# A change to a kernel

A Trainium2 kernel in raw Bass. Each change is traced through the code before it is run; then its result is given, and at the end why.

## The inputs

From the reference program:

~~~python
kernel_name = 'mk_seq_postln_d1_jaxref_r4_5f6fe2'
~~~

The reference program's inputs, by name, type and shape:

~~~text
L0_attn_x: float32 [2, 2048, 256]
L0_attn_Wq: float32 [256, 1024]
L0_attn_Wk: float32 [256, 1024]
L0_attn_Wv: float32 [256, 1024]
L0_attn_Wproj: float32 [1024, 256]
L0_attn_q_rms_w: float32 [64]
L0_attn_k_rms_w: float32 [64]
L0_attn_omega: float32 [16]
L0_attn_u: float32 [16, 64]
L0_ffn_w1_w: float32 [1024, 256]
L0_ffn_w1_s: float32 [1024]
L0_ffn_w2_w: float32 [1024, 256]
L0_ffn_w2_s: float32 [1024]
L0_ffn_h1_w: float32 [1024, 1024]
L0_ffn_h1_s: float32 [1024]
L0_ffn_h2_w: float32 [1024, 1024]
L0_ffn_h2_s: float32 [1024]
L0_ffn_w3_w: float32 [256, 1024]
L0_ffn_w3_s: float32 [256]
~~~

## The kernel

This version passes the check below. Parts that the changes do not touch are left out, as marked.

~~~python
import concourse.bass as bass
from concourse import mybir
from contextlib import ExitStack
F32 = mybir.dt.float32
F32R = mybir.dt.float32r
I32 = mybir.dt.int32
ACT = mybir.ActivationFunctionType
ALU = mybir.AluOpType
AX = mybir.AxisListType
B, T, C = 2, 2048, 256
H, D = 16, 64
HID = 1024
P = 128
TT = T // P
KC = C // P
QB = 512
NQB = T // QB
# ... lines 18 to 20 left out
CB = 4 * D
CV = CB + 2
WCOLS = CV + 2 * D
NBIAS = 4
R_BIAS, R_SHIFT = D, 96
VCOLS = D + 2
HEADS = B * H
PAIRS = HEADS // 2
UNITS = [(qb, kt) for qb in range(NQB) for kt in range(TQ * (qb + 1))]
MAXES = [(qt, kc) for qt in range(TT) for kc in range(qt // TQ + 1)]
NU, NM = len(UNITS), len(MAXES)
LAG, LAG_LO = 2, 4
IDENT_MADE = 2
GP_CONSTANTS = 8 + H + 5 + 14
E_RING, HI_RING, LO_RING, Q_RING = 3, 4, 3, 3
HT = TT // 2
# ... lines 37 to 45 stand in the diff
    return sum(1 for qt, _ in MAXES if qt // TQ <= qb)
def mode_of(v):
    qb, kt = UNITS[v]
    if kt - TQ * qb >= TQ // 2:
        return "F"
    return "F" if kt < TQ * qb and kt % TQ == TQ - 1 else "P"
MODES = [mode_of(v) for v in range(NU)]
def count_of(modes, u):
    n, v = divmod(u, NU)
    return n * sum(m in modes for m in MODES) + sum(m in modes for m in MODES[:v])
def attention_steps():
    extra = []
    def at(when, *step):
        extra.append((when, len(extra), step))
    for j in range(NXT):
# ... lines 61 to 68 stand in the diff
        at(t0 - 2.05, "weights", p)
        for t in range(TT):
            at(t0 - 1.68 + 0.038 * t, "project", p, t)
        for i in range(4):
            at(t0 - 1.36 + 0.06 * i, "square", p, i)
            at(t0 - 1.28 + 0.06 * i, "sum", p, i)
            at(t0 - 1.07 + 0.04 * i, "square", p, i + 4)
            at(t0 - 1.00 + 0.04 * i, "sum", p, i + 4)
        for i in range(ROOT_PARTS):
            at(t0 - 0.84 + 0.01 * i, "root", p, i)
        at(t0 - 0.78, "gate a", p)
        at(t0 - 0.75, "gate exp", p)
        for i in range(8):
            at(t0 - 0.77 + 0.025 * i, "norm", p, i)
        for i in range(GATE_PARTS):
            at(t0 - 0.72 + 0.02 * i, "gate b", p, i)
        for s in range(2):
            n = 2 * p + s
            first = t0 - 0.46 if s == 0 else t0 + 0.015
            at(first, "bias", n)
            for i in range(5):
                at((t0 - 0.89 if s == 0 else t0 + 0.10) + 0.04 * i, "values in", n, i)
            turns = [first + 0.005 + 0.066 * i for i in range(NTURN)]
            for i, when in enumerate(turns):
                at(when, "turn", n, i)
            start, end = (turns[0] + 0.07, t0 + 0.28) if s == 0 else (t0 + 0.29, t0 + 1.29)
            for v, (qt, kc) in enumerate(MAXES):
                qb = qt // TQ
                when = max(start + (end - start) * v / (NM - 1), turns[qb] + 0.07)
                at(when, "max", n, v)
                if v + 1 == maxes_to(qb):
                    at(when + 0.001, "most", n, qb)
                    at(when + 0.002, "shift", n, qb)
    extra.sort()
    steps, done, twice, turned = [], 0, 0, set()
    def extras(until):
        while extra and extra[0][0] <= until:
            step = extra.pop(0)[2]
            steps.append(step)
            if step[0] == "turn":
                turned.add(step)
    extras(0.0)
    length = [min(TQ, TQ * (qb + 1) - kt) for qb, kt in UNITS]
    for u in range(HEADS * NU + LAG_LO):
# ... lines 113 to 139 left out
        extras(done / sum(length))
    steps += [("sums", HEADS - 1), ("sums out", HEADS - 1)]
    assert not extra
    return steps
def attention(nc, x, wq, wk, wv, q_rms_w, k_rms_w, omega, u, yt_dram, recip_dram, rows_dram):
    ctx = ExitStack()
    with ctx:
        def sb(name, shape, dt=F32):
            return ctx.enter_context(nc.sbuf_tensor(name, shape, dt))
# ... lines 149 to 161 left out
        wg = sb("wg", [P, KC, H])
        raw = sb("raw", [P, TT, WCOLS])
        sq = sb("sq", [P, 4, HT, D])
        v_main = [sb(f"v_main{i}", [P, TT, VCOLS], F32R) for i in range(2)]
        v_rest = [sb(f"v_rest{i}", [P, TT, VCOLS], F32R) for i in range(2)]
        v_full = [sb(f"v_full{i}", [P, NQB, TQ // 2, VCOLS]) for i in range(2)]
# ... lines 168 to 173 left out
        bias = [sb(f"bias{i}", [P, TT, NQB]) for i in range(2)]
        away = sb("away", [P, TT, NQB])
        key_no = sb("key_no", [P, TT])
        e_all = sb("e_all", [P, E_RING, QB])
        e_hi = sb("e_hi", [P, HI_RING, QB], F32R)
        e_lo = sb("e_lo", [P, LO_RING, QB], F32R)
        y_out = sb("y_out", [D + 1, 2, QB])
# ... lines 181 to 190 stand in the diff
        kq_lo = [sb(f"kq_lo{i}", [P, QB], F32R) for i in range(2)]
        maxes = sb("maxes", [P, TT, NQB])
        neg_max = [sb(f"neg_max{i}", [P, SQ], F32R) for i in range(2)]
        shift_rows = [sb(f"shift_rows{i}", [P, SQ]) for i in range(2)]
        omega_eff = sb("omega_eff", [P, H])
        slopes = sb("slopes", [P, H])
        u_norm = sb("u_norm", [P, 2, H])
        half = sb("half", [P, H])
# ... lines 199 to 204 left out
        x_first = [raw[:].rearrange("p t c -> p (t c)")[:, (2 + 2 * i) * H * D:(4 + 2 * i) * H * D].rearrange("p (j t c) -> p j t c", t=2, c=C)
# ... lines 206 to 208 left out
        wk_all = raw[:].rearrange("p t c -> p (t c)")[:, 0:2 * H * D].rearrange("p (k h d) -> p k h d", k=KC, d=D)
        ps_s = [pb(f"ps_s{i}") for i in range(2)]
        ps_m = [pb(f"ps_m{i}") for i in range(2)]
# ... lines 212 to 217 left out
        s_cv = sem("s_cv")
        s_ce = sem("s_ce")
        s_pw = sem("s_pw")
        s_const = sem("s_const")
# ... lines 222 to 234 left out
        root = sem("root")
        gate = sem("gate")
        gate_e = sem("gate_e")
        normed = sem("normed")
# ... lines 239 to 257 left out
        lo_by = {"P": sem("lo_by_gp"), "D": sem("lo_by_dve")}
        pv_hi = sem("pv_hi")
        pv_lo = sem("pv_lo")
        y_done = sem("y_done")
        sums_in = [sem(f"sums_in{i}") for i in range(2)]
        sums_done = sem("sums_done")
# ... lines 264 to 272 stand in the diff
        def k_cols(s):
            return s * 2 * D
        def q_cols(s):
            return s * 2 * D + D
        logits = raw[:, :, CB:CV].rearrange("p t s -> p s t")
        def turned(eng, n, qb):
            i = NTURN * n + qb
            eng.wait_ge(hi_dup[i % 2], 48 * (i // 2 + 1))
        def first_bank(j):
            return (ps_p, ps_v[0], ps_v[1], ps_t)[j % 4]
        def work_bank(step):
            return (ps_p, ps_t)[work_no[step] % 2]
        def work_free(eng, step):
            if work_no[step] < 2:
                return
            kind, a, b = works[work_no[step] - 2]
            if kind == "x":
                eng.wait_ge(xt_done, NXT * a + b + 1)
            if kind == "project":
# ... lines 292 to 297 stand in the diff
            eng.wait_ge(lo_by[m], count_of(m, u_) + 1)
        def take_rest(eng, on, n, v):
            u_ = NU * n + v
            qb, kt = UNITS[v]
            off = max(0, kt - TQ * qb) * P
            i = count_of("PD", u_)
            eng.wait_ge(hi_done, i + 1)
            eng.wait_ge(ex_done, u_ + 1)
            if i >= LO_RING:
                eng.wait_ge(pv_lo, i + 1 - LO_RING)
            on.tensor_tensor(e_lo[:, i % LO_RING, off:QB], e_all[:, u_ % E_RING, off:QB],
                             e_hi[:, i % HI_RING, off:QB].bitcast(F32), ALU.subtract).then_inc(lo_by[MODES[v]], 1)
        block = ctx.enter_context(nc.Block())
        @block.sync
        def _(sp):
            sp.dma_start(rms_in[:, 0, :], k_rms_w.partition_broadcast(P)).then_inc(s_par, 16)
            sp.dma_start(omega_eff[:], omega.partition_broadcast(P)).then_inc(s_par, 16)
# ... lines 315 to 317 left out
            for step in steps:
                if step[0] == "x in":
                    b, j = step[1:]
                    if b == 0:
                        rows = slice(j * T // 2, (j + 1) * T // 2)
                        sp.dma_start(x_first[j].rearrange("p j t c -> p (j t) c"), x[rows, :].rearrange("(a p) c -> p a c", p=P)).then_inc(xb_in[j], 16)
# ... lines 324 to 330 left out
                if step[0] == "load":
                    p = step[1]
                    cols = slice(p % (H // 2) * 2 * D, (p % (H // 2) + 1) * 2 * D)
# ... lines 334 to 336 left out
                    for s in range(2):
                        head = p % (H // 2) * 2 + s
                        for c, w in ((k_cols(s), wk), (q_cols(s), wq)):
                            sp.dma_start(w_in[:, :, c:c + D], w[:, head * D:(head + 1) * D].rearrange("(k p) c -> p k c", p=P)).then_inc(w_load, 16)
                if step[0] == "gate b" and step[2] == GATE_PARTS - 1:
                    p = step[1]
                    sp.wait_ge(gate, GATE * (p + 1))
# ... lines 344 to 349 left out
                if step[0] == "turn":
# ... lines 351 to 356 left out
                    if qb == 0:
                        sp.wait_ge(rows_out, 16 * (P // SQ) * (n // 2 + 1))
                        sp.dma_start(k_ext[s][R_BIAS:R_BIAS + NBIAS, :].bitcast(F32), rows_dram[:, s * TT:(s + 1) * TT, :, :].rearrange("c r a j -> c (r a j)")).then_inc(rows_in[s], 16)
# ... lines 360 to 363 left out
                if step[0] == "twice":
# ... lines 365 to 368 left out
                    if grp >= Q_RING:
                        sp.wait_ge(st_full, units_before(*divmod(grp - Q_RING, NQB)))
# ... lines 371 to 385 left out
                if step[0] == "sums":
                    n = step[1]
                    for i in range(2):
                        sp.wait_ge(y_out_done[i], 16 * NQB // 2 * (n + 1))
# ... lines 390 to 397 left out
        def _(gp):
            made = [0]
            def link(ins):
                made[0] += 1
                ins.then_inc(s_cg, 1)
                gp.wait_ge(s_cg, made[0])
# ... lines 404 to 413 left out
            for h in range(H):
                link(nc.gpsimd.memset(slopes[:, h:h + 1], 2.0 ** (-0.5 * (h + 1))))
# ... lines 416 to 419 left out
            link(nc.gpsimd.iota(key_no[:], pattern=[[P, TT]], base=0, channel_multiplier=1,
                               allow_small_or_imprecise_dtypes=True))
            link(nc.gpsimd.iota(away[:], pattern=[[P, TT], [-QB, NQB]], base=0, channel_multiplier=1,
                               allow_small_or_imprecise_dtypes=True))
            link(nc.gpsimd.iota(pos, pattern=[[-1, TT * D]], base=0, channel_multiplier=0,
                               allow_small_or_imprecise_dtypes=True))
            gp.wait_ge(s_cv, 4)
            nc.gpsimd.tensor_tensor(u_norm[:, 1, :], u_norm[:, 0, :], half[:], ALU.pow).then_inc(s_pw, 1)
            gp.wait_ge(s_pw, 1)
# ... lines 429 to 437 left out
            for step in steps:
                if step[0] == "weights":
                    p = step[1]
                    gp.wait_ge(w_load, 80 * (p + 1))
                    gp.wait_ge(wg_done, p + 1)
                    if p >= 1:
                        gp.wait_ge(pj_full, TT * p)
                    for k in range(KC):
                        nc.gpsimd.tensor_tensor(w_hi[:, k, :], w_in[:, k, :], one[:, k:k + 1].broadcast_to([P, WCOLS]), ALU.mult).then_inc(w_first, 1)
                    for k in range(KC):
                        gp.wait_ge(w_first, KC * p + k + 1)
                        nc.gpsimd.tensor_tensor(w_lo[:, k, :], w_in[:, k, :], w_hi[:, k, :].bitcast(F32), ALU.subtract).then_inc(w_done, 1)
                if step[0] == "square":
                    p, i = step[1:]
                    col, rows = (q_cols(0), q_cols(1), k_cols(0), k_cols(1))[i % 4], slice(i // 4 * HT, (i // 4 + 1) * HT)
                    gp.wait_ge(pj_free, TT * p + HT * (i // 4 + 1))
                    if p == 0 and i == 0:
                        gp.wait_ge(s_const, 1)
# ... lines 456 to 467 stand in the diff
                    v = raw[:, :, CV + s * D:CV + (s + 1) * D]
                    if i == 0:
                        gp.wait_ge(pj_free, TT * (n // 2 + 1))
                        if n >= 2:
                            gp.wait_ge(pv_hi, NU * (n - 1))
                            gp.wait_ge(pv_lo, count_of("PD", NU * (n - 1)))
                    if i < 2:
                        nc.gpsimd.tensor_tensor(v_main[s][:, rows, 0:D], v[:, rows, :], one[:, 0:1].unsqueeze(2).broadcast_to([P, HT, D]), ALU.mult).then_inc(v_hi, 1)
                    elif i < 4:
                        gp.wait_ge(v_hi, 2 * n + i - 1)
                        nc.gpsimd.tensor_tensor(v_rest[s][:, rows, 0:D], v[:, rows, :], v_main[s][:, rows, 0:D].bitcast(F32), ALU.subtract).then_inc(v_done, 1)
                    else:
                        nc.gpsimd.tensor_tensor(v_full[s][:, :, :, 0:D], v.rearrange("p (g t) d -> p g t d", t=TQ)[:, :, TQ // 2:, :],
                                                one[:, 0:1].unsqueeze(2).unsqueeze(3).broadcast_to([P, NQB, TQ // 2, D]), ALU.mult).then_inc(v_done, 1)
                if step[0] == "values":
                    n, v = step[1:]
                    if MODES[v] == "P":
                        take_rest(gp, nc.gpsimd, n, v)
        @block.scalar
# ... lines 487 to 494 stand in the diff
                    i = NXT * b + j
                    bank = first_bank(j) if b == 0 else work_bank(step)
                    act.wait_ge(xt_full, i + 1)
                    nc.scalar.activation(xt_hi[:, :, j * 2 * P:(j + 1) * 2 * P],
                                         bank[:].rearrange("p (k t) -> p k t", k=KC), ACT.Copy).then_inc(xt_first, 1)
                    if i == NXT - 1:
                        softplus_start()
                if step[0] == "project":
                    p, t = step[1:]
                    act.wait_ge(pj_full, TT * p + t + 1)
                    if t == 0 and p == 0:
                        act.wait_ge(wg_done, 1)
                    if t == 0 and p >= 1:
                        act.wait_ge(gate, GATE * p)
                        act.wait_ge(normed, 8 * p)
                        act.wait_ge(v_done, 3 * 2 * p)
# ... lines 511 to 518 stand in the diff
                    act.wait_ge(tr_full, i + 1)
                    if i >= 2:
                        act.wait_ge(hi_dup[i % 2], 48 * (i // 2))
                        act.wait_ge(tr_free, i - 1)
                    nc.scalar.activation(kq_hi[i % 2][:], work_bank(step)[:], ACT.Copy, scale=qk_w[:, 0:1]).then_inc(qk_hi, 1)
                if step[0] == "scores":
# ... lines 525 to 528 left out
                    by = bias[n % 2][:, kt, qb:qb + 1]
# ... lines 530 to 532 left out
                    if MODES[v] != "F":
# ... lines 534 to 538 left out
                        nc.scalar.activation(e_hi[:, i % HI_RING, off:QB], ps_s[u_ % 2][:, off:QB], ACT.Exp, bias=by).then_inc(hi_done, 1)
                    if u_ >= E_RING:
                        before = u_ - E_RING
                        if MODES[before % NU] == "F":
                            act.wait_ge(pv_hi, before + 1)
                        else:
                            rest_taken(act, before)
# ... lines 546 to 568 stand in the diff
                ins.then_inc(s_cv, 1)
                dve.wait_ge(s_cv, count[0])
            def constants(part):
                if part == 0:
                    dve.wait_ge(s_par, 80)
# ... lines 574 to 581 stand in the diff
                    link(nc.vector.reciprocal(u_norm[:, 1, :], u_norm[:, 0, :]))
                    link(nc.vector.tensor_tensor(u_gate, u_gate, u_norm[:, 1, :].unsqueeze(2).broadcast_to([P, H, D]), ALU.mult))
                    link(nc.vector.tensor_scalar(rms_in[:, 0, :], rms_in[:, 0, :], D ** -0.5, None, ALU.mult))
                    link(nc.vector.tensor_tensor(u_gate, u_gate, rms_in.broadcast_to([P, H, D]), ALU.mult))
                if part == 2:
                    dve.wait_ge(s_wk, 16)
                    for k in range(KC):
                        link(nc.vector.tensor_tensor(wk_all[:, k, :, :], wk_all[:, k, :, :], u_gate, ALU.mult))
                if part == 3:
                    link(nc.vector.tensor_reduce(wg[:], wk_all, AX.X, ALU.add))
                if part == 4:
                    dve.wait_ge(s_cg, GP_CONSTANTS)
                    link(nc.vector.memset(qk_w[0:D, :], 1.0))
# ... lines 595 to 603 stand in the diff
                        link(nc.vector.memset(q_max[i][D:D + 4, :].bitcast(F32), 1.0))
                        for half_row in range(2):
                            link(nc.vector.tensor_copy(q_max[i][D:D + 2, half_row * TT * D:(half_row + 1) * TT * D], pos[D:D + 2, :]))
# ... lines 607 to 613 stand in the diff
                if step[0] == "x":
                    b, j = step[1:]
                    i = NXT * b + j
                    bank = first_bank(j) if b == 0 else work_bank(step)
                    cols = slice(j * 2 * P, (j + 1) * 2 * P)
                    dve.wait_ge(xt_first, i + 1)
                    nc.vector.tensor_tensor(xt_lo[:, :, cols], bank[:].rearrange("p (k t) -> p k t", k=KC),
                                            xt_hi[:, :, cols].bitcast(F32), ALU.subtract).then_inc(xt_done, 1)
                    if b == 0 and j % 2 == 1 and j < 6:
                        constants(j // 2 + 1)
                if step[0] == "weights":
                    p = step[1]
                    first = p % (H // 2) * 2
                    if p >= 1:
                        dve.wait_ge(w_done, KC * p)
                    nc.vector.tensor_copy(w_in[:, :, CB:CV],
                                          wg[:, :, first:first + 2]).then_inc(wg_done, 1)
                    if p == 0:
                        constants(4)
                def glink(ins):
                    gated[0] += 1
                    ins.then_inc(gate, 1)
                    dve.wait_ge(gate, gated[0])
                if step[0] == "sum":
                    p, i = step[1:]
                    dve.wait_ge(sq_done, 8 * p + i + 1)
# ... lines 640 to 683 stand in the diff
                        assert gated[0] == GATE * (p + 1), gated[0]
                if step[0] == "bias":
                    n = step[1]
# ... lines 687 to 693 stand in the diff
                    i = NTURN * n + qb
                    dve.wait_ge(qk_hi, i + 1)
                    if i >= 2:
                        dve.wait_ge(lo_dup[i % 2], 32 * (i // 2))
                    nc.vector.scalar_tensor_tensor(kq_lo[i % 2][:], work_bank(step)[:], qk_w[:, 0:1], kq_hi[i % 2][:].bitcast(F32),
                                                   ALU.mult, ALU.subtract).then_inc(tr_free, 1)
                if step[0] == "max":
# ... lines 701 to 705 left out
                    if v == 0 and n >= 1:
                        dve.wait_ge(nm_done, NQB * n)
                    if kc == qt // TQ:
                        nc.vector.tensor_tensor_reduce(ps_m[m % 2][:, 0:width], ps_m[m % 2][:, 0:width], mask_row[:, QB - width:QB],
                                                       1.0, NEG, ALU.add, ALU.max, maxes[:, qt, kc:kc + 1]).then_inc(mx_free, 1)
                    else:
                        nc.vector.tensor_reduce(maxes[:, qt, kc:kc + 1], ps_m[m % 2][:, 0:width], AX.X, ALU.max).then_inc(mx_free, 1)
                if step[0] == "most":
                    n, qb = step[1:]
                    dve.wait_ge(mx_free, NM * n + maxes_to(qb))
                    grp = n * NQB + qb
# ... lines 717 to 720 left out
                if step[0] == "shift":
                    n, qb = step[1:]
                    grp = n * NQB + qb
# ... lines 724 to 731 left out
                if step[0] == "take":
                    n, qb = step[1:]
                    grp = n * NQB + qb
# ... lines 735 to 744 left out
        def _(pe):
            pe.wait_ge(s_cg, IDENT_MADE)
            for step in steps:
                if step[0] == "x":
                    b, j = step[1:]
                    i = NXT * b + j
                    bank = first_bank(j) if b == 0 else work_bank(step)
                    if b == 0:
                        pe.wait_ge(xb_in[j // 4], 16)
                        rows = x_first[j // 4][:, j % 4, :, :]
                    else:
                        pe.wait_ge(xr_in[j % 2], 16 * (j // 2 + 1))
                        rows = x_rows[j % 2][:]
                    if b == 1 and j == 0:
                        pe.wait_ge(pj_free, TT * (PAIRS // B))
# ... lines 760 to 768 left out
                if step[0] == "project":
                    p, t = step[1:]
                    if t == 0:
                        pe.wait_ge(w_done, KC * (p + 1))
                        pe.wait_ge(xt_done, NXT * (2 * p // H + 1))
# ... lines 774 to 780 left out
                if step[0] == "turn":
                    n, qb = step[1:]
                    col = k_cols(n % 2)
                    if n == 0 and qb == 0:
                        pe.wait_ge(s_const, 1)
                    if qb == 0:
                        pe.wait_ge(normed, 8 * (n // 2 + 1))
# ... lines 788 to 826 left out
                if step[0] == "values":
# ... lines 828 to 832 left out
                    bank = ps_v[grp % 2]
# ... lines 834 to 857 left out
NTOK = 512
NBLK = B * T // NTOK
OC = HID // P
NT = NTOK // P
# ... lines 862 to 876 left out
def ffn_up(nc, yt_dram, recip_dram, x, wproj, x1_dram, w1_w, w1_s, w2_w, w2_s, h1_w, h1_s, a_dram):
    ctx = ExitStack()
    with ctx:
        def sb(name, shape, dt=F32):
            return ctx.enter_context(nc.sbuf_tensor(name, shape, dt))
# ... lines 882 to 894 left out
        rs = sb("up_rs", [P, 2, NT])
# ... lines 896 to 944 left out
        rows = [(w, slice(4 * i * P, 4 * (i + 1) * P)) for w in (w1_w, w2_w) for i in range(2)] \
# ... lines 946 to 956 left out
        def load_x(sp, i):
            rows = x[i * NTOK:(i + 1) * NTOK, :].rearrange("(t p) c -> p t c", p=P)
            if i > 0:
                sp.wait_ge(x1_out, 16 * i)
            sp.dma_start(x_tok[:], rows).then_inc(x_load, 16)
# ... lines 962 to 972 left out
        def store_x1(sp, i):
            rows = x1_dram[bass.ds(i * NTOK, NTOK), :].rearrange("(t p) c -> p t c", p=P)
            sp.wait_ge(xt_full, 2 * (i + 1))
            sp.dma_start(rows, x_tok[:]).then_inc(x1_out, 16)
# ... lines 977 to 990 left out
        def _(sp):
# ... lines 992 to 1012 left out
        def _(gp):
            nc.gpsimd.memset(ident[:], 0.0).then_inc(made, 1)
            gp.wait_ge(made, 1)
# ... lines 1016 to 1018 left out
            gp.wait_ge(made, 3)
            def root(i):
                gp.wait_ge(var_done, i + 1)
                nc.gpsimd.tensor_tensor(rs[:, 1, :], rs[:, 0, :], power[:], ALU.pow).then_inc(rs_done, 1)
            def first_x(i):
                for m in range(OC * i, OC * (i + 1)):
                    gp.wait_ge(y_load[m % YR], 64 * (m // YR + 1))
                    nc.gpsimd.tensor_tensor(y_in[:, m % YR, :], y_in[:, m % YR, :], r_in[:, m % 2, :], ALU.mult).then_inc(y_scaled, 1)
# ... lines 1027 to 1032 left out
        def _(act):
# ... lines 1034 to 1089 left out
        def _(dve):
# ... lines 1091 to 1093 left out
            def weights(r):
# ... lines 1095 to 1098 left out
                nc.vector.tensor_tensor(lo, src, hi.bitcast(F32), ALU.subtract).then_inc(wt_free, 1)
            def split_y(i, c):
                m = OC * i + c
                dve.wait_ge(yhi_done, m + 1)
                nc.vector.tensor_tensor(y_lo[:, m % 2, :], y_in[:, m % YR, :], y_hi[:, m % 2, :].bitcast(F32), ALU.subtract).then_inc(ylo_done, 1)
            def normalise_x(i):
                dve.wait_ge(x_load, 16 * (i + 1))
                dve.wait_ge(y_used, OC * (i + 1))
                for e in range(2):
                    tok = slice(2 * e, 2 * (e + 1))
                    nc.vector.tensor_tensor(x_tok[:, tok, :], ps_1[e][:].rearrange("p (t c) -> p t c", t=2), x_tok[:, tok, :],
                                            ALU.add).then_inc(sum_done, 1)
# ... lines 1111 to 1120 left out
                nc.vector.tensor_scalar(rs[:, 0, :], mean_var[:, :, 1], EPS_LN, None, ALU.add).then_inc(var_done, 1)
# ... lines 1122 to 1126 left out
            for k in range(2):
                dve.wait_ge(wp_first, k + 1)
                nc.vector.tensor_tensor(wp_lo[:, 4 * k:4 * (k + 1), :], wp_in[k], wp_hi[:, 4 * k:4 * (k + 1), :].bitcast(F32),
                                        ALU.subtract).then_inc(wp_done, 1)
# ... lines 1131 to 1133 left out
            def turn_x(i):
                for e in range(2):
                    dve.wait_ge(xt_hi, 2 * i + e + 1)
                    cut = slice(2 * e * P, 2 * (e + 1) * P)
                    nc.vector.tensor_tensor(x_lo[:, :, cut], ps_t[e][:].rearrange("p (k t) -> p k t", k=KC),
                                            x_hi[:, :, cut].bitcast(F32), ALU.subtract).then_inc(xt_free, 1)
            def body(i, more, first):
                for o in range(OC):
# ... lines 1142 to 1146 left out
                    nc.vector.scalar_tensor_tensor(prod[:, o % 2, :], ps_2[o % 2][:], scale[:, 1, o:o + 1], silu[:, o % 2, :],
                                                   ALU.mult, ALU.mult).then_inc(l1_free, 1)
                    dve.wait_ge(hi_done, OC * i + o + 1)
                    nc.vector.tensor_tensor(p_lo[:, o, :], prod[:, o % 2, :], p_hi[:, o, :].bitcast(F32), ALU.subtract).then_inc(lo_done, 1)
# ... lines 1151 to 1159 left out
        def _(pe):
# ... lines 1161 to 1194 left out
            def body(i, more, first):
                for o in range(OC):
                    col = slice(o * P, (o + 1) * P)
# ... lines 1198 to 1208 left out
                for o in range(OC):
                    col = slice(o * P, (o + 1) * P)
# ... lines 1211 to 1228 left out
def ffn_down(nc, a_dram, x1_dram, h2_w, h2_s, w3_w, w3_s, out):
    ctx = ExitStack()
    with ctx:
        def sb(name, shape, dt=F32):
            return ctx.enter_context(nc.sbuf_tensor(name, shape, dt))
# ... lines 1234 to 1251 left out
        rs = sb("dn_rs", [P, 2, NT])
# ... lines 1253 to 1279 left out
        rows = [(h2_w, slice(i * P, (i + 1) * P)) for i in range(OC)] + [(w3_w, slice(i * P, (i + 1) * P)) for i in range(KC)]
# ... lines 1281 to 1302 left out
        def _(sp):
# ... lines 1304 to 1314 left out
        def _(gp):
            nc.gpsimd.memset(power[:], -0.5)
            nc.gpsimd.memset(ident[:], 0.0).then_inc(made, 1)
            gp.wait_ge(made, 1)
            nc.gpsimd.affine_select(out=ident[:], in_=ident[:], compare_op=ALU.not_equal, fill=1.0, base=0,
                                    pattern=[[-1, P]], channel_multiplier=1).then_inc(made, 1)
            def body(i, more, first):
                gp.wait_ge(var_done, i + 1)
                nc.gpsimd.tensor_tensor(rs[:, 1, :], rs[:, 0, :], power[:], ALU.pow).then_inc(rs_done, 1)
            over_blocks(gp, lambda i: None, body)
        @block.scalar
        def _(act):
# ... lines 1327 to 1356 left out
        def _(dve):
# ... lines 1358 to 1362 left out
            def weights(r):
                dve.wait_ge(wt_hi, r + 1)
                hi, lo = stage_target(r // 2, r % 2, table)
                nc.vector.tensor_tensor(lo, ps_t[r % 2][:].rearrange("p (k c) -> p k c", k=4), hi.bitcast(F32),
                                        ALU.subtract).then_inc(wt_free, 1)
# ... lines 1368 to 1370 left out
            def split_a(i, tiles=range(OC)):
                for k in tiles:
                    dve.wait_ge(ahi_done, OC * i + k + 1)
                    nc.vector.tensor_tensor(a_lo[:, k, :], a_in[:, k, :], a_hi[:, k, :].bitcast(F32), ALU.subtract).then_inc(alo_done, 1)
            def body(i, more, first):
                for o in range(OC):
# ... lines 1377 to 1379 left out
                    nc.vector.tensor_tensor(b_lo[:, o, :], gelu[:, o % 2, :], b_hi[:, o, :].bitcast(F32), ALU.subtract).then_inc(blo_done, 1)
# ... lines 1381 to 1384 left out
                for t in range(NT):
# ... lines 1386 to 1388 left out
                    nc.vector.tensor_tensor(y[:, t, :], ps_o[t % 2][:, 0:C], scale_out[:], ALU.mult).then_inc(l4_free, 1)
                    dve.wait_ge(l4_free, 2 + NT * i + t + 1)
                    nc.vector.tensor_tensor(y[:, t, :], y[:, t, :], x_tok[:, t, :], ALU.add).then_inc(sum_done, 1)
# ... lines 1392 to 1401 left out
                nc.vector.tensor_scalar(rs[:, 0, :], mean_var[:, :, 1], EPS_LN, None, ALU.add).then_inc(var_done, 1)
# ... lines 1403 to 1409 left out
        def _(pe):
# ... lines 1411 to 1423 left out
            def body(i, more, first):
                for o in range(OC):
                    col = slice(o * P, (o + 1) * P)
# ... lines 1427 to 1451 left out
def program(nc, a, out):
    yt = nc.dram_tensor("yt", (B * H, D + 1, T), F32, kind="Internal").ap()
    recip = nc.dram_tensor("recip_sums", (B * H, T), F32, kind="Internal").ap()
    rows = nc.dram_tensor("bias_rows", (NBIAS, 2 * TT, P // SQ, SQ), F32, kind="Internal").ap()
# ... lines 1456 to 1482 left out
~~~

## The check

Each version is built for the chip and then run in the instruction-level simulator with its race detector on. The run must end, and the outputs must be finite and agree with the reference within bounds. A version can fail by a data race, a semaphore race, a deadlock, NaN or inf, wrong values, a read of memory that it has not written, or a refusal by the build. The simulator fills memory that was never written with NaN and refuses most reads of bytes that still belong to an earlier tile.

## Change 1, to the kernel above

~~~diff
--- before.py
+++ after.py
@@ -37,9 +37,9 @@
 NXT = TT // 2
 NTURN = NQB
 SQ = 32
-SOFTPLUS_PARTS = 7
 ROOT_PARTS = 4
-GATE_PARTS = SOFTPLUS_PARTS + 2
+GATE_PARTS = 9
+ARTANH = (1.999999999802812, 0.6666667930744672, 0.39998690902283235, 0.2862072212540878, 0.21393250464669583, 0.24413068752456704)
 def units_to(qb):
     return sum(1 for q, _ in UNITS if q <= qb)
 def maxes_to(qb):
@@ -61,8 +61,8 @@
         if j < 2:
             at(-9.5 + 0.01 * j, "x in", 0, j)
         at(-9.0 + 0.01 * j, "x", 0, j)
-        at(H - 3.4 + 0.16 * j, "x in", 1, j)
-        at(H - 3.1 + 0.16 * j, "x", 1, j)
+        at(H - 2.74 + 0.09 * j, "x in", 1, j)
+        at(H - 2.44 + 0.09 * j, "x", 1, j)
     for p in range(PAIRS):
         t0 = 2.0 * p
         at(t0 - 2.60, "load", p)
@@ -181,10 +181,9 @@
         sums = sb("sums", [P, 2, TT])
         sumsq = sb("sumsq", [P, 4, TT])
         mean_sq = sb("mean_sq", [P, 4, TT])
-        rs = sb("rs", [P, 4, TT])
-        root_t = sb("root_t", [P, 4, TT])
-        g = sb("g", [P, 8, 2, TT])
-        c_jc = sb("c_jc", [P, 2, 2, TT])
+        newton = sb("newton", [P, 4, TT])
+        gx, ge, gs, gp_sum = (sb(f"gate_{i}", [P, 2, TT]) for i in ("x", "e", "s", "sum"))
+        c_all = sb("c_all", [P, 2, TT])
         bias_in = sb("bias_in", [P, 2, 2, 2, TT], F32R)
         bias_out = sb("bias_out", [P, P])
         kq_hi = [sb(f"kq_hi{i}", [P, QB], F32R) for i in range(2)]
@@ -264,9 +263,9 @@
         sums_out = [sem(f"sums_out{i}") for i in range(2)]
         y_out_done = [sem(f"y_out_done{i}") for i in range(2)]
         steps = attention_steps()
-        works = [s for s in steps if s[0] in ("project", "turn") or s[0] == "x" and s[1] == 1]
+        works = [s for s in steps if s[0] in ("project", "turn") or s[0] == "root" and s[2] == 0 or s[0] == "x" and s[1] == 1]
         work_no = {step: i for i, step in enumerate(works)}
-        GATE = 2 + 14 + 2 + 2 + 1
+        GATE = 3 + 2 * GATE_PARTS
         ROOT = 3 + 3 * (ROOT_PARTS - 1)
         def units_before(n, qb):
             return NU * n + units_to(qb)
@@ -292,6 +291,16 @@
                 eng.wait_ge(pj_free, TT * a + b + 1)
             if kind == "turn":
                 eng.wait_ge(tr_free, NTURN * a + b + 1)
+            if kind == "root":
+                eng.wait_ge(gate, GATE * (a + 1))
+                eng.wait_ge(normed, 8 * (a + 1))
+        def scratch(bank):
+            of_root = [bank[:, 4 * TT * i:4 * TT * (i + 1)].rearrange("p (i t) -> p i t", t=TT) for i in range(2)]
+            return (*of_root, bank[:, 8 * TT:20 * TT].rearrange("p (i h t) -> p i h t", h=2, t=TT),
+                    bank[:, 20 * TT:24 * TT].rearrange("p (i h t) -> p i h t", h=2, t=TT))
+        def pair_scratch(p):
+            return scratch(work_bank(("root", p, 0)))
+        omega_g = scratch(ps_m[0])[2]
         split_units = [u_ for u_ in range(HEADS * NU) if MODES[u_ % NU] != "F"]
         def rest_taken(eng, u_):
             m = MODES[u_ % NU]
@@ -456,12 +465,6 @@
                     if p or i >= 4:
                         gp.wait_ge(ss_done, 8 * p + i - 3)
                     nc.gpsimd.tensor_tensor(sq[:, i % 4, :, :], raw[:, rows, col:col + D], raw[:, rows, col:col + D], ALU.mult).then_inc(sq_done, 1)
-                if step[0] == "norm":
-                    p, i = step[1:]
-                    col, rows = (q_cols(0), q_cols(1), k_cols(0), k_cols(1))[i // 2], slice(i % 2 * HT, (i % 2 + 1) * HT)
-                    gp.wait_ge(root, ROOT * (p + 1))
-                    nc.gpsimd.tensor_tensor(raw[:, rows, col:col + D], raw[:, rows, col:col + D],
-                                            rs[:, i // 2, rows].unsqueeze(2).broadcast_to([P, HT, D]), ALU.mult).then_inc(normed, 1)
                 if step[0] == "values in":
                     n, i = step[1:]
                     s, rows = n % 2, slice(i % 2 * HT, (i % 2 + 1) * HT)
@@ -487,8 +490,8 @@
         def _(act):
             nc.scalar.preload_act_table(ACT.Exp)
             def softplus_start():
-                act.wait_ge(s_cv, 6)
-                nc.scalar.activation(g[:, 1, 0, :], g[:, 0, 0, :], ACT.Exp).then_inc(s_ce, 1)
+                act.wait_ge(s_cv, 7)
+                nc.scalar.activation(ge[:, 0, :], gs[:, 0, :], ACT.Exp).then_inc(s_ce, 1)
             for step in steps:
                 if step[0] == "x":
                     b, j = step[1:]
@@ -511,8 +514,8 @@
                     nc.scalar.activation(raw[:, t, :], work_bank(step)[:, 0:WCOLS], ACT.Copy).then_inc(pj_free, 1)
                 if step[0] == "gate exp":
                     p = step[1]
-                    act.wait_ge(gate, GATE * p + 2)
-                    nc.scalar.activation(g[:, 1, :, :], g[:, 0, :, :], ACT.Exp).then_inc(gate_e, 1)
+                    act.wait_ge(gate, GATE * p + 3)
+                    nc.scalar.activation(ge[:], gs[:], ACT.Exp).then_inc(gate_e, 1)
                 if step[0] == "turn":
                     n, qb = step[1:]
                     i = NTURN * n + qb
@@ -546,23 +549,23 @@
                     nc.scalar.activation(e_all[:, u_ % E_RING, off:QB], ps_s[u_ % 2][:, off:QB], ACT.Exp, bias=by).then_inc(ex_done, 1)
         @block.vector
         def _(dve):
-            def softplus(link, heads, x_ap, out_ap, part):
-                e, sm, z, pl, r = (g[:, i, 0:heads, :] for i in (1, 2, 3, 4, 5))
+            def softplus(link, g, heads, part):
+                sm, r, s_ps, z, out = (g[:, i, 0:heads, :] for i in (1, 2, 3, 4, 5))
+                x_in, e, s_sb, pl = (t[:, 0:heads, :] for t in (gx, ge, gs, gp_sum))
                 if part == 0:
                     link(nc.vector.tensor_scalar(sm, e, 2.0, None, ALU.add))
                     link(nc.vector.reciprocal(r, sm))
                 if part == 1:
-                    link(nc.vector.tensor_tensor(sm, e, r, ALU.mult))
-                    link(nc.vector.tensor_tensor(z, sm, sm, ALU.mult))
+                    link(nc.vector.tensor_tensor(s_sb, e, r, ALU.mult))
+                    link(nc.vector.tensor_tensor(s_ps, e, r, ALU.mult))
                 if part == 2:
-                    link(nc.vector.tensor_scalar(pl, z, 1.0 / 15, None, ALU.mult))
-                for k in {2: (13,), 3: (11, 9), 4: (7, 5), 5: (3,)}.get(part, ()):
-                    link(nc.vector.scalar_tensor_tensor(pl, pl, 1.0 / k, z, ALU.add, ALU.mult))
+                    link(nc.vector.tensor_tensor(z, s_sb, s_ps, ALU.mult))
+                    link(nc.vector.tensor_scalar(pl, z, ARTANH[5], None, ALU.mult))
+                for k in {3: (4, 3), 4: (2, 1)}.get(part, ()):
+                    link(nc.vector.scalar_tensor_tensor(pl, pl, ARTANH[k], z, ALU.add, ALU.mult))
                 if part == 5:
-                    link(nc.vector.scalar_tensor_tensor(pl, pl, 1.0, sm, ALU.add, ALU.mult))
-                if part == 6:
-                    link(nc.vector.tensor_scalar(r, x_ap, 0.0, None, ALU.max))
-                    link(nc.vector.scalar_tensor_tensor(out_ap, pl, 2.0, r, ALU.mult, ALU.add))
+                    link(nc.vector.scalar_tensor_tensor(z, pl, ARTANH[0], s_ps, ALU.add, ALU.mult))
+                    link(nc.vector.scalar_tensor_tensor(out, x_in, 0.0, z, ALU.max, ALU.add))
             count = [0]
             def link(ins):
                 count[0] += 1
@@ -574,8 +577,9 @@
                     for i in range(2):
                         link(nc.vector.tensor_tensor(u_sq, u_gate[:, i * H // 2:(i + 1) * H // 2, :], u_gate[:, i * H // 2:(i + 1) * H // 2, :], ALU.mult))
                         link(nc.vector.tensor_reduce(u_norm[:, 0, i * H // 2:(i + 1) * H // 2], u_sq, AX.X, ALU.add))
-                    link(nc.vector.tensor_scalar(g[:, 6, 0, :], omega_eff[:], 0.0, None, ALU.add))
-                    link(nc.vector.scalar_tensor_tensor(g[:, 0, 0, :], g[:, 6, 0, :], -1.0, g[:, 6, 0, :], ALU.mult, ALU.min))
+                    link(nc.vector.tensor_copy(gx[:, 0, :], omega_eff[:]))
+                    link(nc.vector.tensor_copy(omega_g[:, 0, 0, :], omega_eff[:]))
+                    link(nc.vector.scalar_tensor_tensor(gs[:, 0, :], gx[:, 0, :], -1.0, omega_g[:, 0, 0, :], ALU.mult, ALU.min))
                 if part == 1:
                     dve.wait_ge(s_pw, 1)
                     link(nc.vector.tensor_scalar(u_norm[:, 0, :], u_norm[:, 1, :], EPS_U, None, ALU.max))
@@ -595,9 +599,9 @@
                     link(nc.vector.tensor_scalar(rms_col[D:P, 1:2], rms_col[D:P, 1:2], D ** -0.5, None, ALU.mult))
                     link(nc.vector.tensor_tensor(qk_w[D:P, :], rms_col[D:P, 0:1], rms_col[D:P, 1:2], ALU.mult))
                     dve.wait_ge(s_ce, 1)
-                    for i in range(SOFTPLUS_PARTS):
-                        softplus(link, 1, g[:, 6, 0:1, :], g[:, 7, 0:1, :], i)
-                    link(nc.vector.tensor_tensor(omega_eff[:], g[:, 7, 0, :], slopes[:], ALU.mult))
+                    for i in range(6):
+                        softplus(link, omega_g, 1, i)
+                    link(nc.vector.tensor_tensor(omega_eff[:], omega_g[:, 5, 0, :], slopes[:], ALU.mult))
                     nc.vector.tensor_copy(ident_r[:], ident[:])
                     nc.vector.tensor_copy(mask_kq[:], mask_f)
                     for i in range(2):
@@ -607,7 +611,7 @@
                         link(nc.vector.tensor_scalar(q_max[i][D:D + 2, TT * D:2 * TT * D], pos[D:D + 2, :], -float(TT * D), None, ALU.add))
                         for qb in range(NQB):
                             link(nc.vector.tensor_copy(q_ext[i][D:D + 2, qb * QB:(qb + 1) * QB], pos[D:D + 2, 0:QB]))
-                    nc.vector.memset(mean_sq[:], 1.0).then_inc(s_const, 1)
+                    nc.vector.memset(c_all[:], 0.0).then_inc(s_const, 1)
                     dve.wait_ge(s_const, 1)
             constants(0)
             for step in steps:
@@ -640,44 +644,53 @@
                     nc.vector.tensor_reduce(sumsq[:, i % 4, i // 4 * HT:(i // 4 + 1) * HT], sq[:, i % 4, :, :], AX.X, ALU.add).then_inc(ss_done, 1)
                 if step[0] == "root":
                     p, i = step[1:]
+                    rs, root_t, _, _ = pair_scratch(p)
                     if i == 0:
                         rooted = [ROOT * p]
                         dve.wait_ge(ss_done, 8 * (p + 1))
-                        if p >= 1:
-                            dve.wait_ge(normed, 8 * p)
+                        work_free(dve, step)
                     def rlink(ins):
                         rooted[0] += 1
                         ins.then_inc(root, 1)
                         dve.wait_ge(root, rooted[0])
                     if i == 0:
                         rlink(nc.vector.tensor_scalar(mean_sq[:], sumsq[:], 1.0 / D, EPS_RMS, ALU.mult, ALU.add))
-                        rlink(nc.vector.tensor_scalar(root_t[:].bitcast(I32), mean_sq[:].bitcast(I32), 1, None, ALU.logical_shift_right))
-                        rlink(nc.vector.tensor_scalar(rs[:].bitcast(I32), root_t[:].bitcast(I32), -1.0, float(0x5F3759DF), ALU.mult, ALU.add))
+                        rlink(nc.vector.tensor_scalar(root_t.bitcast(I32), mean_sq[:].bitcast(I32), 1, None, ALU.logical_shift_right))
+                        rlink(nc.vector.tensor_scalar(rs.bitcast(I32), root_t.bitcast(I32), -1.0, float(0x5F3759DF), ALU.mult, ALU.add))
                     else:
-                        rlink(nc.vector.tensor_tensor(root_t[:], rs[:], rs[:], ALU.mult))
-                        rlink(nc.vector.scalar_tensor_tensor(root_t[:], root_t[:], -0.5, mean_sq[:], ALU.mult, ALU.mult))
-                        rlink(nc.vector.scalar_tensor_tensor(rs[:], root_t[:], 1.5, rs[:], ALU.add, ALU.mult))
+                        rlink(nc.vector.tensor_tensor(newton[:], mean_sq[:], rs, ALU.mult))
+                        rlink(nc.vector.scalar_tensor_tensor(newton[:], newton[:], -0.5, rs, ALU.mult, ALU.mult))
+                        rlink(nc.vector.scalar_tensor_tensor(rs, newton[:], 1.5, rs, ALU.add, ALU.mult))
                     if i == ROOT_PARTS - 1:
                         assert rooted[0] == ROOT * (p + 1)
                 if step[0] == "gate a":
                     p = step[1]
                     gated = [GATE * p]
-                    glink(nc.vector.tensor_tensor(g[:, 6, :, :], logits, rs[:, 2:4, :], ALU.mult))
-                    glink(nc.vector.scalar_tensor_tensor(g[:, 0, :, :], g[:, 6, :, :], -1.0, g[:, 6, :, :], ALU.mult, ALU.min))
+                    rs, _, g, _ = pair_scratch(p)
+                    for x_out in (gx[:], g[:, 0, :, :]):
+                        glink(nc.vector.tensor_tensor(x_out, logits, rs[:, 2:4, :], ALU.mult))
+                    glink(nc.vector.scalar_tensor_tensor(gs[:], gx[:], -1.0, g[:, 0, :, :], ALU.mult, ALU.min))
+                if step[0] == "norm":
+                    p, i = step[1:]
+                    rs = pair_scratch(p)[0]
+                    col, rows = (q_cols(0), q_cols(1), k_cols(0), k_cols(1))[i // 2], slice(i % 2 * HT, (i % 2 + 1) * HT)
+                    nc.vector.tensor_tensor(raw[:, rows, col:col + D], raw[:, rows, col:col + D],
+                                            rs[:, i // 2, rows].unsqueeze(2).broadcast_to([P, HT, D]), ALU.mult).then_inc(normed, 1)
                 if step[0] == "gate b":
                     p, i = step[1:]
+                    _, _, g, c_jc = pair_scratch(p)
                     first = p % (H // 2) * 2
                     if i == 0:
                         dve.wait_ge(gate_e, p + 1)
-                    if i < SOFTPLUS_PARTS:
-                        softplus(glink, 2, g[:, 6, :, :], g[:, 7, :, :], i)
-                    if i == SOFTPLUS_PARTS:
-                        glink(nc.vector.tensor_tensor(c_jc[:, 0, :, :], g[:, 7, :, :],
-                                                      omega_eff[:, first:first + 2].unsqueeze(2).broadcast_to([P, 2, TT]), ALU.mult))
+                    softplus(glink, g, 2, i)
+                    if i == 6:
+                        for c in (c_all[:], c_jc[:, 0, :, :]):
+                            glink(nc.vector.tensor_tensor(c, g[:, 5, :, :], omega_eff[:, first:first + 2].unsqueeze(2).broadcast_to([P, 2, TT]), ALU.mult))
+                    if i == 7:
                         glink(nc.vector.tensor_tensor(c_jc[:, 1, :, :], c_jc[:, 0, :, :], key_no[:].unsqueeze(1).broadcast_to([P, 2, TT]), ALU.mult))
-                    if i == SOFTPLUS_PARTS + 1:
-                        glink(nc.vector.tensor_copy(bias_in[:, :, 0, :, :], c_jc[:]))
-                        glink(nc.vector.tensor_tensor(bias_in[:, :, 1, :, :], c_jc[:], bias_in[:, :, 0, :, :].bitcast(F32), ALU.subtract))
+                        glink(nc.vector.tensor_copy(bias_in[:, :, 0, :, :], c_jc))
+                    if i == 8:
+                        glink(nc.vector.tensor_tensor(bias_in[:, :, 1, :, :], c_jc, bias_in[:, :, 0, :, :].bitcast(F32), ALU.subtract))
                         if p >= 1:
                             dve.wait_ge(rows_out, 16 * (P // SQ) * p)
                         glink(nc.vector.transpose(bias_out[:], bias_in[:].rearrange("p x h s t -> p (x h s t)").bitcast(F32)))
@@ -687,7 +700,7 @@
                     dve.wait_ge(gate, GATE * (n // 2 + 1))
                     if n >= 2:
                         dve.wait_ge(ex_done, NU * (n - 1))
-                    nc.vector.tensor_tensor(bias[n % 2][:], away[:], c_jc[:, 0, n % 2, :].unsqueeze(2).broadcast_to([P, TT, NQB]),
+                    nc.vector.tensor_tensor(bias[n % 2][:], away[:], c_all[:, n % 2, :].unsqueeze(2).broadcast_to([P, TT, NQB]),
                                             ALU.mult).then_inc(bias_done, 1)
                 if step[0] == "turn":
                     n, qb = step[1:]
~~~

### Trace

**Step 1. Hunks in order.**
- `GATE_PARTS = 9`, `ARTANH` added, `SOFTPLUS_PARTS` removed.
- Second-batch `"x in"` moves from `H - 3.4 + 0.16 * j` to `H - 2.74 + 0.09 * j`, and `"x"` from `H - 3.1 + 0.16 * j` to `H - 2.44 + 0.09 * j`.
- SBUF `rs`, `root_t`, `g`, `c_jc` go; `newton`, `gx`, `ge`, `gs`, `gp_sum`, `c_all` come.
- `works` gains `("root", p, 0)`; `GATE = 3 + 2 * GATE_PARTS`.
- `work_free` gains a root case; `scratch` views sit in `ps_p`/`ps_t`, and `omega_g` in `ps_m[0]`.
- "norm" moves from GpSimd to Vector.
- Scalar waits `s_cv` 7 and `GATE * p + 3`.
- Softplus is rewritten; the constants use `omega_g`; the `s_const` memset targets `c_all`.
- Root, gate a, gate b and bias use the new names.

**Step 2. Do the semaphore counts agree?** Gate a makes 3 increments. Gate b parts 0 to 5 make 2 each, so 12; parts 6, 7 and 8 make 2 each, so 6. The total is 21 = 3 + 18 = GATE. Root makes 3 + 3·3 = 12 = ROOT. In `constants(0)` the two trips give 4 increments and then three more, so 7, matching `act.wait_ge(s_cv, 7)`. The counts agree.

**Step 3. Do the scratch views fit one bank?** TT = 16. The views take columns 0:64, 64:128, 128:320 (6·2·16) and 320:384 (2·2·16). The largest `g` index is 5. A bank holds 512 fp32, so they fit.

**Step 4. Does any Vector instruction take two PSUM tensor inputs?** The Trainium skill's PSUM page says the second would be read as zeros.
- `r` reads only `sm`; `s_sb` and `s_ps` read SBUF `e` and PSUM `r`.
- `z` reads SBUF `s_sb` and PSUM `s_ps`; each Horner line reads SBUF `pl` and PSUM `z`.
- `out` reads SBUF `x_in` and PSUM `z`.
- `newton` lines read `mean_sq` or `newton` with `rs`; the `rs` line reads `newton` and `rs`.
- Gate a reads `logits` with `rs`, then `gx` with `g[:, 0]`. Norm reads `raw` with `rs`; `c_jc` lines pair with `key_no` or `bias_in`.

There is one PSUM input each, and all PSUM writes are 4 bytes wide.

**Step 5. Is the arithmetic right?** With e = exp(-|x|) and s = e/(e+2), log(1+e) = 2 artanh(s). The chain gives s·(A0 + A1 z + ...), with A0 ≈ 2 and A1 ≈ 2/3, and max(x, 0) is added. The Newton line gives rs·(1.5 − 0.5·m·rs²). Both hold.

**Step 6. Is the moved norm ordered?** `rlink` waits after the last `rs` write. Squares are finished, since root waited for `ss_done` 8(p+1). The projection that overwrites `raw` still has `act.wait_ge(normed, 8 * p)`, and PE turn 0 waits `normed`. Only Vector increments `normed` now. Ordered.

**Step 7. Who else touches a root's bank?** Root p starts at t0−0.84 and its gate ends at t0−0.56. The two works before it are projections, and `work_free(dve, step)` waits their `pj_free`. The work two later waits GATE and `normed`. For pair 7 (t0 = 14) the gate ends at 13.44, and the first second-batch "x" is at 16 − 2.44 = 13.56, so no work falls between root and gate end. `omega_g` is finished before `s_const`, which PE awaits at the first turn, ahead of any max on `ps_m[0]`. The bank sharing closes.

**Step 8. Does the new spacing keep SP and PE in step?** PE reads `x_rows[j % 2]` after `xr_in[j % 2]`, so there are two slots. "x in" j+2 overwrites the slot that "x" j reads, so SP must wait for that transpose. That wait is in lines 324 to 330, left out; without it the overwrite would race.

Old times: "x in" 3 at 12.60 + 0.48 = 13.08, "x" 1 at 12.90 + 0.16 = 13.06. The refill stood just after the read that frees its slot.

New times: "x in" j+2 at 13.44 + 0.09j, "x" j at 13.56 + 0.09j. The refill now stands 0.12 before the read. Thus SP halts at "x in" 3 (13.53) until PE has passed "x" 1 (13.65).

**Step 9. Does PE need anything from SP between those two places?** Pair 7, s = 0, n = 14: `first` = 14 − 0.46 = 13.54, and `turns` are 13.545, 13.611, 13.677, 13.743. Max v = 0 is at `turns[0] + 0.07` = 13.615. The merged list reads, in part:
- 13.53 "x in" 3
- 13.545 turn (14, 0)
- 13.56 "x" 0
- 13.611 turn (14, 1)
- 13.615 max (14, 0)
- 13.62 "x in" 4
- 13.65 "x" 1

`extra.sort()` fixes this order for every engine.

The max's operands are filled by the copies that `hi_dup` counts; `turned` waits `48 * (i // 2 + 1)`, and i = 56 gives 48·29 = 1392. Who issues them? A count of 48 is three DMAs. Scalar's "turn" branch is printed whole and issues none. GpSimd's printed loop has no "turn" branch. SP has `if step[0] == "turn":`, so the copies are SP's, with their lines left out.

SP runs its list in order, so turn (14, 0)'s copies sit behind "x in" 3.

**Step 10. The cycle.** "x" 0 passes, having `xr_in` and `pj_free` 128, and this releases "x in" 2. SP then halts at "x in" 3, awaiting the transpose of "x" 1. PE runs turn 0, "x" 0 and turn 1, then reaches max (14, 0) and awaits `hi_dup[0]` 1392. That needs SP's turn (14, 0), behind "x in" 3. "x" 1 stands behind the max on PE, so neither moves. The max's own wait is in PE lines left out; the helper `turned` and the `turns[qb] + 0.07` spacing fit a wait there, and the max needs those rows. In the old list SP's refill waited on a PE step already ahead of it, so no such loop existed.

**Step 11. Remaining places.** `c_all` is fully written in gate b part 6 before "bias" reads it. `mean_sq` is fully written at root part 0, so losing its memset leaves no hole. `ge` is rewritten by Scalar only after `GATE * p + 3`, past Vector's earlier reads.

**Step 12. Weighing.** Arithmetic, PSUM operands, bank sharing and counts hold. The retimed "x in"/"x" pair forms an SP–PE cycle at head 14, fixed by list order and so present on every schedule. It rests on two waits in unseen lines, both required by the two-slot ring and by the turned rows. The forecast is a deadlock.

Verdict before the run: it deadlocks (chance of passing: 17 in 100).

### Result

The version deadlocked.

~~~text
DeadlockException: Deadlock detected!
simulate(): machine quiescent with 5 timeline(s) still parked — deadlock:
  Core 0: PE waits for SP, SP waits for PE.
  Core 0: PE is stuck at I-27398 (EventSemaphore, just before kernel.py:816): hi_dup0 (Sem132) is 1344 and must be >= 1392. SP I-1268 (DMACopy, kernel.py:364) would add 16, but comes 1 instruction after I-1266, where SP is stuck; 107 more instructions would add to it.
  Core 0: SP is stuck at I-1266 (DMACopy, kernel.py:339): xt_full (Sem111) is 9 and must be >= 10. PE I-27416 (Matmult, kernel.py:779) would add 1, but comes 13 instructions after I-27398, where PE is stuck; 6 more instructions would add to it.
  Core 0: ACT is stuck at I-10321 (EventSemaphore, just before kernel.py:542): st_full (Sem148) is 546 and must be >= 547. PE I-27404 (Matmult, kernel.py:836) would add 1, but comes 4 instructions after I-27398, where PE is stuck; 733 more instructions would add to it.
  Core 0: PL is stuck at I-4728 (EventSemaphore, just before kernel.py:317): hi_done (Sem149) is 355 and must be >= 356. ACT I-10322 (Activation, kernel.py:542) would add 1, but comes 1 instruction after I-10321, where ACT is stuck; 476 more instructions would add to it.
  Core 0: DVE is stuck at I-17374 (EventSemaphore, just before kernel.py:722): mx_full (Sem142) is 560 and must be >= 561. PE I-27399 (Matmult, kernel.py:816) would add 1, but comes 1 instruction after I-27398, where PE is stuck; 719 more instructions would add to it.
~~~

## Trying a fix

Steps 8 to 10 found this fault. SP's line shows `xt_full` at 9, short of the 10 that "x" 1 brings; PE's line shows `hi_dup0` at 1344, short of 1392, whose copy follows on SP. Each "x in" j must follow "x" j-2 in the list, so its offset moves.

~~~diff
--- before.py
+++ after.py
@@ -62,5 +62,5 @@
             at(-9.5 + 0.01 * j, "x in", 0, j)
         at(-9.0 + 0.01 * j, "x", 0, j)
-        at(H - 2.74 + 0.09 * j, "x in", 1, j)
+        at(H - 2.61 + 0.09 * j, "x in", 1, j)
         at(H - 2.44 + 0.09 * j, "x", 1, j)
     for p in range(PAIRS):
~~~

"x in" j now stands at 13.39 + 0.09j, between "x" j-2 at 13.38 + 0.09j and "x" j at 13.56 + 0.09j. SP's refill then waits only on an earlier PE step. The "x" times stay, clear of the gate's end at 13.44, and no count changes. "x in" 0 still precedes the load at 13.40. Steps after head 14 have not run, so a hidden fault there is the main risk. Chance of passing: 87 in 100.

The patched version passed the check.

With the refills moved, the check found no other fault; the patched version was not run on a chip. The patch cures the fault: the waits stay, and only the list position of the eight second-batch refills moves. It gives up part of the change's lead, since each refill now stands 0.17 ahead of its own read where the change had 0.30. The patch puts every second-batch refill from "x in" 2 on after the read that frees its slot. That is more than the fault shown demands: the order is needed only where PE must have a later copy from SP before that read, as it must for "x in" 3.

## Why change 1 failed

A refill that waits for a read must not stand, in the step list, ahead of a copy from the refilling queue that the reading engine needs before that read. The rule comes from the code's in-order list and the message. Before the change, refill j + 2 stood 0.02 after "x" j. A chip would hang too (not run): the Trainium skill's hang page lists unsatisfiable semaphore waits as a cause.

The trace in hindsight. The forecast was right. Step 10 decided it, on the merged order in step 9 and the slot spacing in step 8, and these steps hold. In step 7, `work_free` waits only the `pj_free` of the work two back, the one on the root's bank, which is enough. Steps 8 to 10 inferred three things from left-out lines: the SP refill wait, the SP turn copies and the PE wait before the max. The message bears out all three. The patched version keeps the rewritten softplus, the PSUM scratch and the moved norm, so those closures stood up in the simulator.

To carry over. When a change retimes a refill and its read in a step list that several engines walk in order, compare refill j + slots with read j: if the refill comes first, look for a step between them where the reading engine needs a later transfer from the refilling queue.
